# A change to a kernel

A Trainium2 kernel in raw Bass. Each change is traced through the code before it is run; then its result is given, and at the end why.

## The inputs

From the reference program:

~~~python
kernel_name = 'mk_gps_d1_gnn_r16_c44b5e'
~~~

The reference program's inputs, by name, type and shape:

~~~text
x: float32 [3125, 512]
src: int32 [53125]
dst: int32 [53125]
L0_gnn_Wq: float32 [2, 512, 512]
L0_gnn_bq: float32 [2, 512]
L0_gnn_Wk: float32 [2, 512, 512]
L0_gnn_Wv: float32 [2, 512, 512]
L0_gnn_Wo: float32 [2, 512, 512]
L0_gnn_bo: float32 [2, 512]
L0_gnn_W1: float32 [2, 128, 512]
L0_gnn_b1: float32 [2, 128]
L0_gnn_W2: float32 [2, 512, 128]
L0_gnn_b2: float32 [2, 512]
L0_gnn_g1: float32 [2, 512]
L0_gnn_beta1: float32 [2, 512]
L0_gnn_g2: float32 [2, 512]
L0_gnn_beta2: float32 [2, 512]
L0_gnn_ln_g: float32 [512]
L0_gnn_ln_b: float32 [512]
L0_mix_Wq: float32 [512, 512]
L0_mix_bq: float32 [512]
L0_mix_Wk: float32 [512, 512]
L0_mix_bk: float32 [512]
L0_mix_Wv: float32 [512, 512]
L0_mix_bv: float32 [512]
L0_mix_Wp: float32 [512, 512]
L0_mix_bp: float32 [512]
L0_ffn_Wg: float32 [512, 8]
L0_ffn_bg: float32 [8]
L0_ffn_W1: float32 [8, 512, 128]
L0_ffn_b1: float32 [8, 128]
L0_ffn_W2: float32 [8, 128, 512]
L0_ffn_b2: float32 [8, 512]
~~~

## The kernel

This version passes the check below. Parts that the changes do not touch are left out, as marked.

~~~python
import itertools
from contextlib import ExitStack
import concourse.bass as bass
from concourse import mybir
P = 128
N, D, H, DH = 3125, 512, 8, 64
NT = 25
ROWS = [min(P, N - P * t) for t in range(NT)]
CHUNKS = [(c, min(512, N - c)) for c in range(0, N, 512)]
NCK = len(CHUNKS)
NE = 53125
ET = 416
# ... lines 13 to 40 left out
GROUPS = [list(range(6 * g, min(6 * g + 6, NT))) for g in range(5)]
NODE_TILES = [list(range(4 * c, min(4 * c + 4, NT))) for c in range(NCK)]
# ... lines 43 to 45 left out
    def up(self, by=1):
        self.n += by
        return self.sem, by
# ... lines 49 to 58 left out
def build(nc, A, out):
    with ExitStack() as ctx:
# ... lines 61 to 147 left out
        const_made = sem("const_made")
        filled = sem("filled")
# ... lines 150 to 156 left out
        ln_stat, ln_var, ln_std = sem("ln_stat"), sem("ln_var"), sem("ln_std")
# ... lines 158 to 163 left out
        def fill_program():
            dve.memset(zero, 0.0).then_inc(filled, 1)
            dve.memset(Y0[:, 512 * (NT - 1):512 * NT - 256], 0.0).then_inc(filled, 1)
            dve.memset(Y0[:, 512 * NT - 256:512 * NT], 0.0).then_inc(filled, 1)
# ... lines 168 to 178 left out
        def first_loads():
# ... lines 180 to 183 left out
            sp.wait_ge(filled, 3)
# ... lines 185 to 200 left out
        def zero_part(i):
            l, q = divmod(i, 5)
# ... lines 203 to 212 left out
        def norm_x_dve(g):
            tiles = GROUPS[g]
            a, b = tiles[0], tiles[-1] + 1
            if g == 4:
                dve.wait_ge(filled, 3)
            dve.wait_ge(x_in[g], 32 if g == 4 else 16)
            for t in tiles:
                dve.bn_stats(out=st[:, 6 * t:6 * t + 6], in_=Yt0[:, t, :]).then_inc(ln_stat, 1)
            dve.wait_ge(ln_stat, b)
            for t in tiles:
                dve.bn_aggr(out=mv[:, t, :], in_=st[:, 6 * t:6 * t + 6]).then_inc(*step_v.up())
            dve.wait_ge(*step_v.now())
            dve.tensor_scalar(rs[:, a:b], mv[:, a:b, 1], EPS, None, ALU.add).then_inc(ln_var, 1)
# ... lines 226 to 228 left out
            for t in tiles:
                dve.tensor_scalar(Yt0[:, t, :], Yt0[:, t, :], mv[:, t, 0:1], rs[:, t:t + 1],
                                  ALU.subtract, ALU.mult).then_inc(xn_made, 1)
        def low_weights():
            for n in range(12):
                dve.wait_ge(w_hi, n + 1)
                dve.tensor_tensor(Wl0[:, n // 4, n % 4, :], stage[:, n % 4, :],
                                  Wh0[:, n // 4, n % 4, :].bitcast(F32), ALU.subtract).then_inc(w_lo, 1)
        def spread_act(g):
            a, b = GROUPS[g][0], GROUPS[g][-1] + 1
            act.wait_ge(ln_var, g + 1)
# ... lines 240 to 268 left out
        def index_dve():
# ... lines 270 to 295 left out
            dve.scalar_tensor_tensor(out=toL, in0=iotaT[:, :], scalar=float(ET), in1=nodeL,
                                     op0=ALU.add, op1=ALU.subtract).then_inc(*step_v.up())
# ... lines 298 to 308 left out
            dve.tensor_tensor(t0, iotaT[:, :], df_t[:, :, 0], ALU.subtract).then_inc(*step_v.up())
# ... lines 310 to 316 left out
            dve.scalar_tensor_tensor(out=fv_t, in0=df_t, scalar=FAR, in1=nf_t, op0=ALU.subtract, op1=ALU.mult
# ... lines 318 to 325 left out
            dve.tensor_tensor(t1, goes, t1, ALU.subtract).then_inc(*step_v.up())
# ... lines 327 to 332 left out
            dve.scalar_tensor_tensor(out=t0, in0=nodeL, scalar=FAR, in1=t1, op0=ALU.subtract, op1=ALU.mult
# ... lines 334 to 353 left out
            dve.scalar_tensor_tensor(out=w2, in0=w0, scalar=FAR, in1=nf_t, op0=ALU.subtract, op1=ALU.mult
# ... lines 355 to 361 left out
        def index_pe():
# ... lines 363 to 365 left out
            for i, (table, _) in enumerate(TABLES):
# ... lines 367 to 375 left out
        def index_act():
            for i, (_, to) in enumerate(TABLES):
# ... lines 378 to 380 left out
        def head_pe(u):
            if u + HEAD < NT:
                columns_pe(u + HEAD)
            if u >= NT + 2 and u % 2:
                next(index_of_pe, None)
# ... lines 386 to 398 left out
        def branch_low(n):
            dve.wait_ge(w_hi, 12 + n + 1)
            dve.tensor_tensor(Ml[:, n // 4, n % 4, :], Mraw[:, n // 4, n % 4, :],
                              Mh[:, n // 4, n % 4, :].bitcast(F32), ALU.subtract).then_inc(w_lo, 1)
        def head_dve(u):
            if u in (1, 5, 11):
                norm_x_dve({1: 2, 5: 3, 11: 4}[u])
            if u >= HEAD:
                next(index_of_dve, None)
# ... lines 408 to 414 left out
        def tail_act(u):
            if u + HEAD < NT:
                columns_act(u + HEAD)
            if u >= NT + 2 and u % 2:
                next(index_of_act, None)
            if NT + 12 <= u < NT + 24:
                branch_high(u - NT - 12)
        def head_sp(e):
            if e == 0:
                sp.wait_ge(filled, 1)
# ... lines 425 to 431 left out
        def idle(u):
            pass
        QKV_E = 3 * NT
        TURN0 = (0, 3 * NT, 5 * NT)
        def qkv_dve(l, xs, beside):
            dve.wait_ge(row_in, ROW_Q[l])
            dve.tensor_scalar(rowsb[:, 0, :], rowsb[:, 0, :], 0.125, None, ALU.mult).then_inc(*step_v.up())
            def low(u):
# ... lines 440 to 442 left out
                dve.tensor_tensor(xs[:, u % 2, 1, :, 0:r], xT[:, :, P * t:P * t + r],
                                  xs[:, u % 2, 0, :, 0:r].bitcast(F32), ALU.subtract).then_inc(x_lo, 1)
# ... lines 445 to 501 left out
        def qkv_sp(l, beside):
            for e in range(QKV_E):
                beside(e)
                t, w = divmod(e, 2) if e < 2 * NT else (e - 2 * NT, 2)
# ... lines 506 to 538 left out
        for rest in (index_of_pe, index_of_act, index_of_dve):
            for _ in rest:
                pass
# ... lines 542 to 544 left out
            WoL = under.enter_context(nc.sbuf_tensor("WoL", [P, 4, 512], F32R))
            WoH = under.enter_context(nc.sbuf_tensor("WoH", [P, 4, 512], F32R))
            WA2r = under.enter_context(nc.sbuf_tensor("WA2r", [P, 4, 512], F32R))
        WA = sb("WA", [P, 3, 4, 512])
        def agg_tensors(l):
            with ExitStack() as under:
                under.enter_context(nc.sbuf_tensor(f"under_agg{l}", [P, 12800], F32))
                hi = [under.enter_context(nc.sbuf_tensor(f"aggH{l}_{i}", [P, 4, 512], F32R)) for i in range(2)]
# ... lines 553 to 588 left out
        def crowd_views(Y):
# ... lines 590 to 594 left out
            wide = [take(HC, P + 1) for _ in range(2)] + [take(HC, P) for _ in range(4)]
            return wide, take(P, HC), take(P, HC), take(P, P), [
                take(HC, 2 * NJ).rearrange("p (j k) -> p j k", k=2) for _ in range(2)]
# ... lines 598 to 618 left out
        def out_sp(views):
# ... lines 620 to 629 left out
            for s in range(OUT * NT):
                t, k = divmod(s, OUT)
# ... lines 632 to 637 left out
        def out_pe(views):
# ... lines 639 to 647 left out
            for s in range(OUT * NT):
                t, k = divmod(s, OUT)
# ... lines 650 to 676 left out
        def out_dve(views):
# ... lines 678 to 680 left out
            for s in range(OUT * NT):
                t, k = divmod(s, OUT)
# ... lines 683 to 700 left out
        def out_act(views):
            qT, oT, qb, ob, outb, Wp = views
            yield
            for s in range(OUT * NT):
                t, k = divmod(s, OUT)
# ... lines 706 to 721 left out
        def turn_table(l):
            order = [("hot", 0), ("hot", 1), ("q", 0)]
            order += [("k", n) for n in range(LOOK[l])]
            for g in range(NQ + AGG_AT):
                b, x = divmod(g, 2)
# ... lines 727 to 779 left out
        def clear_slots(l):
# ... lines 781 to 784 left out
            last.then_inc(filled, 1)
# ... lines 786 to 857 left out
        def branch_dve():
# ... lines 859 to 861 left out
            def low(t):
                r = ROWS[t]
                dve.wait_ge(x_hi, 2 * NT + t + 1)
                dve.tensor_tensor(xs0[:, t % 2, 1, :, 0:r], xT[:, :, P * t:P * t + r],
                                  xs0[:, t % 2, 0, :, 0:r].bitcast(F32), ALU.subtract).then_inc(x_lo, 1)
# ... lines 867 to 889 left out
            def query(t):
# ... lines 891 to 899 left out
                dve.tensor_tensor(h8(q), h8(q), s.unsqueeze(2).to_broadcast([r, H, DH]), ALU.subtract).then_inc(m_neg, 1)
# ... lines 901 to 912 left out
            for i in range(2):
                dve.memset(vb[i][:, :, DH], 1.0).then_inc(filled, 1)
            dve.memset(BD, 0.0).then_inc(filled, 1)
            dve.wait_ge(row_in, 16 * 4)
            for t in range(NT):
# ... lines 918 to 922 left out
                if t == 0:
                    dve.wait_ge(filled, 6)
# ... lines 925 to 949 left out
        def attend_pool(l, begin):
# ... lines 951 to 954 left out
            else:
                pool.wait_ge(w2_mm, WO)
# ... lines 957 to 985 left out
            pool.wait_ge(filled, 7 + l)
# ... lines 987 to 1005 left out
        def attend_pe(l, side):
# ... lines 1007 to 1053 left out
            def score(n):
                g, i = divmod(n, 4)
                j, c = divmod(n, NCH)
# ... lines 1057 to 1087 left out
            for g in range(NQ + AGG_AT):
                b, x = divmod(g, 2)
                next(side, None)
                for i in range(4):
                    if 4 * g + LOOK[l] + i < ET:
                        turn_k(4 * g + LOOK[l] + i)
                    if i == 1:
                        next(side, None)
# ... lines 1096 to 1101 left out
                next(side, None)
# ... lines 1103 to 1108 left out
                next(side, None)
        def attend_dve(l, side, begin, work_free):
# ... lines 1111 to 1159 left out
            for g in range(NQ + AGG_AT):
                b, x = divmod(g, 2)
                next(side, None)
                if 4 * g + LOOK[l] + 1 < ET:
                    empty_k(4 * g + LOOK[l] + 1)
                next(side, None)
# ... lines 1166 to 1169 left out
                next(side, None)
# ... lines 1171 to 1178 left out
                next(side, None)
        def attend_act(l, side, begin, work_free):
# ... lines 1181 to 1207 left out
            act.wait_ge(filled, 7 + l)
# ... lines 1209 to 1212 left out
            for g in range(NQ + AGG_AT):
                b, x = divmod(g, 2)
                next(side, None)
                for i in (0, 2, 3):
                    if 4 * g + LOOK[l] + i < ET:
                        empty_k(4 * g + LOOK[l] + i)
                    if i == 0:
                        next(side, None)
                if x == 1 and b + 1 < NJ:
                    empty_q(b + 1)
                next(side, None)
                if 0 <= g - 1 < NQ:
                    exps_of(g - 1)
                next(side, None)
# ... lines 1227 to 1238 left out
        def crowded(l):
# ... lines 1240 to 1324 left out
            def crowd_dve():
# ... lines 1326 to 1330 left out
                for j in range(NJ):
# ... lines 1332 to 1347 left out
                    dve.tensor_tensor(sA, sA, sC, ALU.subtract).then_inc(x_dve, 1)
# ... lines 1349 to 1487 left out
        def join_dve(l):
# ... lines 1489 to 1509 left out
            dve.tensor_scalar(linkp, link, 1.0, BIG, ALU.subtract, ALU.mult).then_inc(*step_v.up())
# ... lines 1511 to 1514 left out
            dve.tensor_tensor(X, flat(fixm), Z, ALU.subtract).then_inc(exp_arg, 1)
# ... lines 1516 to 1524 left out
            dve.tensor_tensor(Z3[:, :, 1], X3[:, :, 1], Z3[:, :, 1], ALU.subtract).then_inc(*step_v.up())
            done()
            scan(W_, Z, 1, 0)
            dve.scalar_tensor_tensor(out=W_, in0=link[:, 1:SEQ + 1], scalar=1.0, in1=W_, op0=ALU.subtract, op1=ALU.mult
# ... lines 1529 to 1537 left out
            def low(i):
                k, b = divmod(i, TB)
                dve.wait_ge(part_hi, 8 * l + i + 1)
                dve.tensor_tensor(partL[0:TP, i, :], part[k][:, b, :], partH[0:TP, i, :].bitcast(F32), ALU.subtract
                                  ).then_inc(sel, 1)
            for i in range(8):
                k, b = divmod(i, TB)
# ... lines 1545 to 1555 left out
        def join_pe(l):
            if l == 0:
                setup_pe()
            for kind in range(2):
                pe.wait_ge(*next_of(jd_seen))
                src = wide[kind][:, 0:SEQ].rearrange("p (t k) -> p t k", k=2)
                for i in range(8):
                    k, b = divmod(i, TB)
# ... lines 1564 to 1566 left out
            for i in range(8):
                k, b = divmod(i, TB)
# ... lines 1569 to 1595 left out
        ag_tr, ag_ev, wo_mm, wo_add = sem("ag_tr"), sem("ag_ev"), sem("wo_mm"), sem("wo_add")
        nrm, nrm_a, coef = sem("nrm"), sem("nrm_a"), sem("coef")
        LN_FIN, LN_MOE = len(GROUPS), len(GROUPS) + 4
        w1_mm, relu, w2_mm, ff_add = sem("w1_mm"), sem("relu"), sem("w2_mm"), sem("ff_add")
        WO = 4 * NCK
# ... lines 1601 to 1609 left out
        def wo_low(l):
            for k in range(4):
                dve.wait_ge(w_hi, WO_CUT[l] + k + 1)
                dve.tensor_tensor(WoL[:, k, :], Wo[:, k, :], WoH[:, k, :].bitcast(F32), ALU.subtract).then_inc(w_lo, 1)
# ... lines 1614 to 1626 left out
        def is_normal(e, stage_no, c):
            e.wait_ge(nrm, NCK * stage_no + c + 1)
            e.wait_ge(nrm_a, NCK * stage_no + c + 1)
        def finish_pe(l):
# ... lines 1631 to 1640 left out
            for t in NODE_TILES[0]:
                turn_row(t)
            for c, (c0, cn) in enumerate(CHUNKS):
                hi, lo = aggH[c % 2], aggL[c % 2]
                cw = cn + cn % 2
                pe.wait_ge(ag_lo, NT * l + NODE_TILES[c][-1] + 1)
                for f in range(4):
                    if c:
                        pe.wait_ge(wo_add, WO * l + 4 * (c - 1) + f + 1)
# ... lines 1650 to 1656 left out
                    mm.then_inc(wo_mm, 1)
                    if c + 1 < NCK and f < len(NODE_TILES[c + 1]):
                        turn_row(NODE_TILES[c + 1][f])
            for c, (c0, cn) in enumerate(CHUNKS):
                for i in range(5):
                    e = 5 * c + i
                    bank, o = PS[e % 4], e - 4
                    if o < 0:
                        pe.wait_ge(wo_add, WO * (l + 1))
                    elif o % 5 == 0:
                        pe.wait_ge(relu, NCK * l + o // 5 + 1)
                    else:
                        pe.wait_ge(ff_add, WO * l + 4 * (o // 5) + o % 5)
                    if i == 0:
                        is_normal(pe, 2 * l, c)
                        for k in range(4):
                            mm = pe.matmul(bank[:, 0:cn], W1[:, k, :], xT[:, k, c0:c0 + cn], start=(k == 0), stop=(k == 3))
                        mm.then_inc(w1_mm, 1)
                    else:
                        if i == 1:
                            pe.wait_ge(relu, NCK * l + c + 1)
                        pe.matmul(bank[:, 0:cn], W2[:, (i - 1) * P:i * P], work[:, c % 3, 0:cn], start=True, stop=True
                                  ).then_inc(w2_mm, 1)
        def finish_act(l, meanwhile, beside_ff):
            for c, (c0, cn) in enumerate(CHUNKS):
                for t in NODE_TILES[c]:
                    r, o0 = ROWS[t], P * t - c0
                    act.wait_ge(ag_tr, NT * l + t + 1)
                    if c >= 2:
                        act.wait_ge(wo_mm, WO * l + 4 * (c - 1))
# ... lines 1687 to 1690 left out
            def normalise(c):
                c0, cn = CHUNKS[c]
                for f in range(2, 4):
                    last = act.activation(xT[:, f, c0:c0 + cn], xT[:, f, c0:c0 + cn], ACT.Identity,
                                          bias=small[:, 4 + f:5 + f], scale=small[:, f:f + 1])
                last.then_inc(nrm_a, 1)
            act.wait_ge(ln_var, LN_FIN + 2 * l + 1)
# ... lines 1698 to 1700 left out
            for c, (c0, cn) in enumerate(CHUNKS):
                if c + 1 < NCK:
                    normalise(c + 1)
                act.wait_ge(w1_mm, NCK * l + c + 1)
                if c >= 3:
                    act.wait_ge(w2_mm, WO * l + 4 * (c - 2))
                act.activation(work[:, c % 3, 0:cn], PS[5 * c % 4][:, 0:cn], ACT.Relu, bias=vec[:, C_B1 + l:C_B1 + l + 1]
                               ).then_inc(relu, 1)
                beside_ff(c)
            act.wait_ge(ln_var, LN_FIN + 2 * l + 2)
# ... lines 1711 to 1713 left out
            return (normalise(c) for c in range(1, NCK))
        def finish_dve(l, meanwhile):
            def done():
                dve.wait_ge(*step_v.now())
            def coeffs(n, cg, cb):
# ... lines 1719 to 1722 left out
                dve.tensor_scalar(sc_, mv[:, 0:4, 1], EPS, None, ALU.add).then_inc(ln_var, 1)
# ... lines 1724 to 1730 left out
                dve.tensor_tensor(off, vec[:, cb + 4 * l:cb + 4 * l + 4], off, ALU.subtract).then_inc(coef, 1)
                dve.wait_ge(coef, n)
            def normalise(c):
                c0, cn = CHUNKS[c]
                for f in range(2):
                    last = dve.tensor_scalar(xT[:, f, c0:c0 + cn], xT[:, f, c0:c0 + cn], small[:, f:f + 1],
                                             small[:, 4 + f:5 + f], ALU.mult, ALU.add)
                last.then_inc(nrm, 1)
            def low_row(t):
                r, c = ROWS[t], t // 4
                o0 = P * t - CHUNKS[c][0]
                dve.wait_ge(ag_ev, NT * l + t + 1)
                dve.tensor_tensor(aggL[c % 2][:, :, o0:o0 + r], k4(PS[4 + t % 2][:, :])[:, :, 0:r],
                                  aggH[c % 2][:, :, o0:o0 + r].bitcast(F32), ALU.subtract).then_inc(ag_lo, 1)
            wo_low(l)
            for t in NODE_TILES[0]:
                low_row(t)
            dve.wait_ge(vec_in, 16)
            for c, (c0, cn) in enumerate(CHUNKS):
                for f in range(4):
                    i = WO * l + 4 * c + f + 1
                    dve.wait_ge(wo_mm, i)
                    dve.scalar_tensor_tensor(out=xT[:, f, c0:c0 + cn], in0=PS[f][:, 0:cn],
                                             scalar=vec[:, C_BO + 4 * l + f:C_BO + 4 * l + f + 1],
                                             in1=xT[:, f, c0:c0 + cn], op0=ALU.add, op1=ALU.add).then_inc(wo_add, 1)
                    dve.wait_ge(wo_add, i)
                    dve.bn_stats(out=st4[:, f, c, :], in_=xT[:, f, c0:c0 + cn]).then_inc(*step_v.up())
                    if c + 1 < NCK and f < len(NODE_TILES[c + 1]):
                        low_row(NODE_TILES[c + 1][f])
# ... lines 1760 to 1764 left out
            for c, (c0, cn) in enumerate(CHUNKS):
                if c + 1 < NCK:
                    normalise(c + 1)
                for f in range(4):
                    i = WO * l + 4 * c + f + 1
# ... lines 1770 to 1772 left out
                    dve.scalar_tensor_tensor(out=xT[:, f, c0:c0 + cn], in0=PS[(5 * c + f + 1) % 4][:, 0:cn],
                                             scalar=vec[:, C_B2 + 4 * l + f:C_B2 + 4 * l + f + 1],
                                             in1=xT[:, f, c0:c0 + cn], op0=ALU.add, op1=ALU.add).then_inc(ff_add, 1)
                    dve.wait_ge(ff_add, i)
                    dve.bn_stats(out=st4[:, f, c, :], in_=xT[:, f, c0:c0 + cn]).then_inc(*step_v.up())
# ... lines 1778 to 1781 left out
            return (normalise(c) for c in range(2, NCK))
        def nothing(*_):
            pass
# ... lines 1785 to 1794 left out
        for side in sides:
            next(side)
# ... lines 1797 to 1800 left out
        for side in sides:
            for _ in side:
                pass
# ... lines 1804 to 1832 left out
        def cut_dve(n):
            if n < 12:
                dve.wait_ge(w_hi, 28 + n + 1)
                dve.tensor_tensor(Wl1[:, n // 4, n % 4, :], Wraw[:, n // 4, n % 4, :],
                                  Wh1[:, n // 4, n % 4, :].bitcast(F32), ALU.subtract).then_inc(w_lo, 1)
# ... lines 1838 to 1841 left out
        def x1_ready(t):
            if t % 4 == 0:
                next(later_act, None)
            is_normal(act, 1, t // 4)
        def beside_x1(u):
            if u % 4 == 0:
                next(later_dve, None)
# ... lines 1849 to 1865 left out
        def work_free1(e):
            e.wait_ge(w2_mm, WO)
# ... lines 1868 to 1878 left out
        join_dve(1)
        join_pe(1)
        join_act(1)
        join_pool(1)
# ... lines 1883 to 1889 stand in the diff
        def cut_first(n):
            if n < 8:
                act.wait_ge(wa_in, WA_IN[1] + 64)
                act.activation(W1hi[:, n // 2, 4 * (n % 2):4 * (n % 2) + 4, :],
                               W1raw[:, n // 2, 4 * (n % 2):4 * (n % 2) + 4, :], ACT.Copy).then_inc(w_hi, 1)
        def cut_second(c):
            if 2 <= c < 6:
# ... lines 1897 to 1908 stand in the diff
                                   ).then_inc(filled, 1)
        finish_sp(1, first_experts)
        finish_pe(1)
        later_act = finish_act(1, cut_first, cut_second)
# ... lines 1913 to 1915 left out
        res_mix, res_row, x2_made, xf_made = sem("res_mix"), sem("res_row"), sem("x2_made"), sem("xf_made")
        comb_made = sem("comb_made")
        h_hi, h_lo = sem("h_hi"), sem("h_lo")
        combd = dram("combd", [NCK * 8, 512])
# ... lines 1920 to 1923 left out
        xlo = [WoH, WA2r]
        q1 = qblk1[:, :, :, :].rearrange("p k b s -> p (k b s)")
        combB = [rowsb[:, 0, :], rowsb[:, 3, :], q1[:, 0:512], q1[:, 512:1024]]
        hid = [mt[:, 1536 + 512 * i:2048 + 512 * i] for i in range(2)]
        hidH = [workR[:, i, :] for i in range(3)]
        hidL = [mtR[:, i, :] for i in range(3)]
        downs, ups = [PS[0], PS[1], PS[2], PS[3]], [PS[6], PS[7]]
        UNITS, STEPS, AHEAD = 8 * NCK, 24, 4
        def turn_no(c, kind, i=0):
            n = len(NODE_TILES[c])
            return 10 * c + (i, n + i, 2 * n, 2 * n + 1)[kind]
        def turn_bank(e):
            return PS[4 + e % 2]
        def bank_free(e):
            c, i = divmod(e - 2, 10)
            n = len(NODE_TILES[c])
# ... lines 1940 to 1947 left out
        def down_no(c, x, i):
            return 32 * c + len(NODE_TILES[c]) * x + i
        def unit_done(u):
            c, x = divmod(u, 8)
            return down_no(c, x, len(NODE_TILES[c]) - 1) + 1
        def halves(c):
            tiles = NODE_TILES[c]
            return list(enumerate(tiles))[0:2], list(enumerate(tiles))[2:4]
# ... lines 1956 to 1960 left out
        def fetch_res(t):
            r, u = ROWS[t], t % 2
            if t >= 2:
                sp.wait_ge(x2_made, t - 1)
            sp.dma_start(stage[0:r, u, :], A["x"][P * t:P * t + r, :]).then_inc(x_in[u], 16)
            if t >= 2:
                sp.wait_ge(res_mix, t - 1)
            sp.dma_start(stage[0:r, 2 + u, :], mixd[P * t:P * t + r, :]).then_inc(x_in[2 + u], 16)
# ... lines 1969 to 1983 stand in the diff
                pool.tensor_tensor(stage[0:r, u, :], stage[0:r, u, :], stage[0:r, 2 + u, :], ALU.add).then_inc(res_mix, 1)
                pool.wait_ge(res_mix, t + 1)
                pool.wait_ge(row_in, 128)
                pool.tensor_tensor(stage[0:r, u, :], stage[0:r, u, :], rowsb[0:r, 2, :], ALU.add).then_inc(res_row, 1)
        def front_pe(c):
            def rows_turn(i, t):
                e, r = turn_no(c, 0, i), ROWS[t]
                is_normal(pe, 3, c)
                if e >= 2:
                    bank_free(e)
                for k in range(4):
                    mm = pe.transpose(turn_bank(e)[0:r, k * P:(k + 1) * P], xT[:, k, cols(t)], ident[:, :])
                mm.then_inc(mo_tr, 1)
            def columns_turn(i, t):
                e, r = turn_no(c, 1, i), ROWS[t]
                pe.wait_ge(xf_made, t + 1)
                bank_free(e)
                for k in range(4):
                    mm = pe.transpose(turn_bank(e)[:, k * P:k * P + r], fx[t % 4][0:r, k * P:(k + 1) * P], ident[0:r, 0:r])
                mm.then_inc(mo_tr, 1)
            first, second = halves(c)
            for s in range(STEPS):
# ... lines 2006 to 2015 stand in the diff
                    pe.wait_ge(x_lo, TURN0[2] + NODE_TILES[c][-1] + 1)
                    bank_free(e)
                    for i, t in first + second:
                        to = turn_bank(e)[0:ROWS[t], 16 * i:16 * i + 16]
                        for k in range(4):
# ... lines 2021 to 2027 stand in the diff
                    for i, t in first + second:
                        mm = pe.transpose(turn_bank(e)[0:104, P * i:P * i + ROWS[t]], combF[0:ROWS[t], i, :],
                                          ident[0:ROWS[t], 0:ROWS[t]])
                    mm.then_inc(mo_tr, 1)
                yield
        def front_act(c):
            tiles, cn = NODE_TILES[c], CHUNKS[c][1]
            a, b = tiles[0], tiles[-1] + 1
            first, second = halves(c)
            rr = P if len(tiles) == 4 else ROWS[tiles[-1]]
            for s in range(STEPS):
                if s in (0, 1):
                    for i, t in (first, second)[s]:
                        e, r = turn_no(c, 0, i), ROWS[t]
                        act.wait_ge(mo_tr, e + 1)
# ... lines 2043 to 2060 stand in the diff
                        act.wait_ge(w2_mm, OUT0 + down_no(c - 1, 0, 0) + 1)
                        act.wait_ge(ct_out, 16 * c)
                    act.activation(cTr[0:72, 0:cn], turn_bank(e)[0:72, 0:cn], ACT.Copy)
                    act.activation(cTf[96:104, 0:cn], turn_bank(e)[96:104, 0:cn], ACT.Copy).then_inc(ct_ev, 1)
                yield
        def front_dve(c):
            tiles = NODE_TILES[c]
            a, n = tiles[0], len(tiles)
            b = a + n
            rr = P if n == 4 else ROWS[tiles[-1]]
            first, second = halves(c)
            def done():
                dve.wait_ge(*step_v.now())
            def spread():
                done()
                for t in tiles:
                    dve.bn_aggr(out=mv[:, t, :], in_=st[:, 6 * t:6 * t + 6]).then_inc(*step_v.up())
                done()
                dve.tensor_scalar(rs[:, a:b], mv[:, a:b, 1], EPS, None, ALU.add).then_inc(ln_var, 1)
            def over_spread(no):
                dve.wait_ge(ln_std, LN_MOE + no)
                dve.reciprocal(rs[:, a:b], rs[:, a:b]).then_inc(*step_v.up())
            def residual(t):
                r, u = ROWS[t], t % 2
                dve.scalar_tensor_tensor(out=fx[t % 4][0:r, :], in0=fx[t % 4][0:r, :], scalar=mv[0:r, t, 0:1],
                                         in1=rowsb[0:r, 1, :], op0=ALU.subtract, op1=ALU.mult).then_inc(*step_v.up())
                done()
                dve.wait_ge(res_row, t + 1)
                if t >= 8:
                    q = t % 4
                    dve.wait_ge(st_out[q], 16 * (2 * uses(QKV_E, 4, q) + (t - 8) // 4 + 1))
                dve.scalar_tensor_tensor(out=Yt[0:r, t % 8, :], in0=fx[t % 4][0:r, :], scalar=rs[0:r, t:t + 1],
                                         in1=stage[0:r, u, :], op0=ALU.mult, op1=ALU.add).then_inc(x2_made, 1)
            def low(i, t):
# ... lines 2095 to 2098 left out
                dve.tensor_tensor(xlo[c % 2][:, :, in_chunk(t)], k4(turn_bank(turn_no(c, 1, i))[:, :])[:, :, 0:r],
                                  xTr[:, :, cols(t)].bitcast(F32), ALU.subtract).then_inc(x_lo, 1)
# ... lines 2101 to 2116 left out
            for s in range(STEPS):
                if s == 0 and c:
                    next(later_dve, None)
                if s in (2, 3):
                    for i, t in (first, second)[s - 2]:
                        dve.wait_ge(t0_ev, t + 1)
# ... lines 2123 to 2151 stand in the diff
                    dve.wait_ge(const_made, 5)
                    dve.wait_ge(vec_in, 96)
                    tt(pr_, lg[:, :, 0:8], bgr[0:rr, :].unsqueeze(1).to_broadcast([rr, n, 8]), ALU.add)
                    dve.tensor_tensor(pr_, pr_, lg[:, :, 8:16], ALU.add).then_inc(lg_read, 1)
# ... lines 2156 to 2162 stand in the diff
                    done()
# ... lines 2164 to 2176 stand in the diff
                        dve.wait_ge(mo_tr, turn_no(c - 1, 3) + 1)
                    else:
                        dve.wait_ge(filled, FILL0 + 2)
                    tt(cF[:, :, 96:104], cb_, pr_, ALU.mult)
                    dve.tensor_copy(cR[:, :, 0:9:8, :], cF[:, :, 96:104].unsqueeze(2).to_broadcast([rr, n, 2, 8])
                                    ).then_inc(*step_v.up())
                    done()
                    dve.tensor_tensor(cF[:, :, 32:40], cF[:, :, 96:104], cR[:, :, 0, :].bitcast(F32), ALU.subtract
                                      ).then_inc(comb_made, 1)
# ... lines 2186 to 2197 stand in the diff
            sp.dma_start(rowsb[:, 1, :], A["ln_g"].partition_broadcast(P)).then_inc(row_in, 16)
            sp.dma_start(rowsb[:, 2, :], A["ln_b"].partition_broadcast(P)).then_inc(row_in, 16)
            sp.wait_ge(wo_mm, 2 * WO)
            sp.dma_start(W2raw, A["EW2"].rearrange("e f o -> f e o")).then_inc(g_in, 16)
            sp.wait_ge(m_st, 16 * NT)
            fetch_res(0)
            fetch_res(1)
            sp.dma_start(wg, A["Wg"].rearrange("(k p) e -> p k e", p=P)).then_inc(vec_in, 16)
            sp.dma_start(bgr, A["bg"].partition_broadcast(P)).then_inc(vec_in, 16)
            sp.wait_ge(filled, FILL0 + 1)
            for i in range(3):
                sp.dma_start(rowsb[32 * i:32 * i + 8, 0, :], A["Eb2"]).then_inc(vec_in, 16)
            def fetch_comb(v):
                c, x = divmod(v, 8)
                cn = CHUNKS[c][1]
                if x == 0:
                    sp.wait_ge(ct_out, 16 * (c + 1))
                if v >= 4:
                    sp.wait_ge(scaled, JOIN0 + v - 3)
                elif v == 0:
                    sp.wait_ge(filled, FILL0 + B2_LOW)
                sp.dma_start(combB[v % 4][:, 0:cn], combd[v].partition_broadcast(P)[:, 0:cn]).then_inc(slot_in[v % 4], 16)
            def outputs(c):
# ... lines 2221 to 2237 stand in the diff
        def moe_pool():
# ... lines 2239 to 2247 stand in the diff
            pool.wait_ge(filled, FILL0 + WG_LOW)
# ... lines 2249 to 2258 stand in the diff
                cw = cn + cn % 2
                if u >= 2:
                    pe.wait_ge(relu, HID0 + u - 1)
                if x == 0:
                    pe.wait_ge(x_lo, TURN0[2] + NODE_TILES[c][-1] + 1)
                for k in range(4):
                    hi, lo = xTr[:, k, c0:c0 + cw], xlo[c % 2][:, k, 0:cw]
                    pe.matmul(ups[u % 2][:, 0:cw], W1lo[:, k, x, :], hi, start=(k == 0), stop=False)
# ... lines 2267 to 2278 stand in the diff
                    for i, t in enumerate(NODE_TILES[c]):
                        if c:
                            pe.wait_ge(ff_add, OUT0 + 4 * (c - 1) + i + 1)
                        pe.matmul(downs[i][0:ROWS[t], :], cTr[0:72, in_chunk(t)], b2cat[0:72, :], start=True, stop=False)
                pe.wait_ge(h_lo, u + 1)
                for i, t in enumerate(NODE_TILES[c]):
                    hi, lo = hidH[u % 3][:, in_chunk(t)], hidL[u % 3][:, in_chunk(t)]
# ... lines 2286 to 2289 left out
                    if i == 1:
                        next(ahead, None)
                next(ahead, None)
        def moe_act():
# ... lines 2294 to 2301 stand in the diff
                if u >= 2:
# ... lines 2303 to 2336 stand in the diff
        moe_pe()
        moe_act()
        moe_dve()
        area.close()
# ... lines 2341 to 2371 left out
~~~

## The check

Each version is built for the chip and then run in the instruction-level simulator with its race detector on. The run must end, and the outputs must be finite and agree with the reference within bounds. A version can fail by a data race, a semaphore race, a deadlock, NaN or inf, wrong values, a read of memory that it has not written, or a refusal by the build. The simulator fills memory that was never written with NaN and refuses most reads of bytes that still belong to an earlier tile.

## Change 1, to the kernel above

~~~diff
--- before.py
+++ after.py
@@ -1883,7 +1883,7 @@
         W1raw = Y[:, 0:4096].rearrange("p (k e f) -> p k e f", k=4, e=8)
         W2raw = G[:, 8:16, :]
         HID0, OUT0, JOIN0, CUT0, FILL0 = 2 * NCK, 2 * WO, 16, WO_CUT[1] + 4, 8
-        WG_LOW, B2_LOW = 20, 21
+        W1_LOW, WG_LOW, B2_LOW = 11, 20, 21
         def first_experts():
             for k in range(4):
                 sp.dma_start(W1raw[:, k], A["EW1"][:, k * P:(k + 1) * P, :].rearrange("e p f -> p e f")).then_inc(wa_in, 16)
@@ -1897,12 +1897,13 @@
                 act.wait_ge(g_in, 16 + 16)
                 for e in range(2 * (c - 2), 2 * (c - 1)):
                     act.activation(W2hi[:, e, :], W2raw[:, e, :], ACT.Copy).then_inc(w_hi, 1)
-        def lows_pool():
+        def first_lows():
             for n in range(8):
                 k, half = n // 2, slice(4 * (n % 2), 4 * (n % 2) + 4)
                 pool.wait_ge(w_hi, CUT0 + n + 1)
                 pool.tensor_tensor(W1lo[:, k, half, :], W1raw[:, k, half, :], W1hi[:, k, half, :].bitcast(F32), ALU.subtract
                                    ).then_inc(filled, 1)
+        def second_lows():
             for e in range(8):
                 pool.wait_ge(w_hi, CUT0 + 8 + e + 1)
                 pool.tensor_tensor(W2lo[:, e, :], W2raw[:, e, :], W2hi[:, e, :].bitcast(F32), ALU.subtract
@@ -1969,15 +1970,15 @@
         def front_sp(c):
             tiles = NODE_TILES[c]
             for s in range(STEPS):
-                if 6 <= s < 6 + len(tiles) and tiles[s - 6] + 2 < NT:
-                    fetch_res(tiles[s - 6] + 2)
-                if s == 22:
+                if 8 <= s < 8 + len(tiles) and tiles[s - 8] + 2 < NT:
+                    fetch_res(tiles[s - 8] + 2)
+                if s == 23:
                     sp.wait_ge(ct_ev, c + 1)
                     cn = CHUNKS[c][1]
                     sp.dma_start(combd[8 * c:8 * c + 8, 0:cn], cTf[96:104, 0:cn]).then_inc(ct_out, 16)
                 yield
-        def front_pool(c):
-            for t in NODE_TILES[c]:
+        def front_pool(tiles):
+            for t in tiles:
                 r, u = ROWS[t], t % 2
                 pool.wait_ge(x_in[u], 16 * (t // 2 + 2))
                 pool.wait_ge(x_in[2 + u], 16 * (t // 2 + 2))
@@ -2006,10 +2007,10 @@
                 if s in (0, 1):
                     for i, t in (first, second)[s]:
                         rows_turn(i, t)
-                if s in (13, 14):
-                    for i, t in (first, second)[s - 13]:
+                if s in (15, 16):
+                    for i, t in (first, second)[s - 15]:
                         columns_turn(i, t)
-                if s == 16:
+                if s == 18:
                     e = turn_no(c, 2)
                     if c == 0:
                         pe.wait_ge(filled, FILL0 + WG_LOW)
@@ -2021,7 +2022,7 @@
                             pe.matmul(to, xTr[:, k, cols(t)], wgcat[:, k, :], start=(k == 0), stop=False)
                             mm = pe.matmul(to, xlo[c % 2][:, k, in_chunk(t)], wgcat[:, k, :], start=False, stop=(k == 3))
                     mm.then_inc(mo_tr, 1)
-                if s == 22:
+                if s == 23:
                     e = turn_no(c, 3)
                     pe.wait_ge(comb_made, c + 1)
                     bank_free(e)
@@ -2043,18 +2044,18 @@
                         act.activation(fx[t % 4][0:r, :], turn_bank(e)[0:r, :], ACT.Copy).then_inc(t0_ev, 1)
                 if s == 2:
                     next(later_act, None)
-                if s in (4, 11):
-                    act.wait_ge(ln_var, LN_MOE + 2 * c + 1 + (s == 11))
+                if s in (4, 13):
+                    act.wait_ge(ln_var, LN_MOE + 2 * c + 1 + (s == 13))
                     act.activation(rs[:, a:b], rs[:, a:b], ACT.Sqrt).then_inc(ln_std, 1)
-                if s in (13, 14):
-                    for i, t in (first, second)[s - 13]:
+                if s in (15, 16):
+                    for i, t in (first, second)[s - 15]:
                         e, r = turn_no(c, 1, i), ROWS[t]
                         act.wait_ge(mo_tr, e + 1)
                         act.activation(xTr[:, :, cols(t)], k4(turn_bank(e)[:, :])[:, :, 0:r], ACT.Copy).then_inc(x_hi, 1)
-                if s == 18:
+                if s == 20:
                     act.wait_ge(exp_arg, 2 + c + 1)
                     act.activation(pr[0:rr, a:b, :], pr[0:rr, a:b, :], ACT.Exp).then_inc(exp_made, 1)
-                if s == 22:
+                if s == 23:
                     e = turn_no(c, 3)
                     act.wait_ge(mo_tr, e + 1)
                     if c:
@@ -2123,29 +2124,29 @@
                         dve.bn_stats(out=st[:, 6 * t:6 * t + 6], in_=fx[t % 4]).then_inc(*step_v.up())
                     if s == 3:
                         spread()
-                if s == 5:
+                if s == 7:
                     over_spread(2 * c + 1)
                     dve.wait_ge(row_in, 128)
                     done()
-                if 5 <= s < 5 + n:
-                    residual(tiles[s - 5])
-                if s in (9, 10):
-                    for i, t in (first, second)[s - 9]:
+                if 7 <= s < 7 + n:
+                    residual(tiles[s - 7])
+                if s in (11, 12):
+                    for i, t in (first, second)[s - 11]:
                         dve.wait_ge(x2_made, t + 1)
                         dve.bn_stats(out=st[:, 6 * t:6 * t + 6], in_=Yt[:, t % 8, :]).then_inc(*step_v.up())
-                    if s == 10:
+                    if s == 12:
                         spread()
-                if s == 12:
+                if s == 14:
                     over_spread(2 * c + 2)
                     done()
-                if s in (12, 13):
-                    for i, t in (first, second)[s - 12]:
+                if s in (14, 15):
+                    for i, t in (first, second)[s - 14]:
                         dve.tensor_scalar(fx[t % 4], Yt[:, t % 8, :], mv[:, t, 0:1], rs[:, t:t + 1], ALU.subtract, ALU.mult
                                           ).then_inc(xf_made, 1)
-                if s in (14, 15):
-                    for i, t in (first, second)[s - 14]:
+                if s in (16, 17):
+                    for i, t in (first, second)[s - 16]:
                         low(i, t)
-                if s == 17:
+                if s == 19:
                     e = turn_no(c, 2)
                     lg = turn_bank(e)[0:rr, 0:16 * n].rearrange("p (t e) -> p t e", e=16)
                     dve.wait_ge(mo_tr, e + 1)
@@ -2156,7 +2157,7 @@
                     dve.wait_ge(lg_read, c + 1)
                     red(pr_, ALU.max)
                     dve.tensor_tensor(pr_, pr_, wide, ALU.subtract).then_inc(exp_arg, 1)
-                if s == 19:
+                if s == 21:
                     dve.wait_ge(exp_made, 2 + c + 1)
                     red(pr_, ALU.add)
                     dve.reciprocal(one, one).then_inc(*step_v.up())
@@ -2164,13 +2165,13 @@
                     tt(pr_, pr_, wide, ALU.mult)
                     dve.tensor_copy(ta_, pr_).then_inc(*step_v.up())
                     done()
-                if s == 20:
+                if s == 21:
                     best()
                     dve.tensor_copy(cb_, tx_).then_inc(*step_v.up())
                     dve.scalar_tensor_tensor(out=ta_, in0=tx_, scalar=-4.0, in1=ta_, op0=ALU.mult, op1=ALU.add
                                              ).then_inc(*step_v.up())
                     done()
-                if s == 21:
+                if s == 22:
                     best()
                     tt(cb_, cb_, tx_, ALU.add)
                     if c:
@@ -2186,12 +2187,13 @@
                 yield
         def fronts(front):
             return itertools.chain.from_iterable(front(c) for c in range(1, NCK))
-        def start_ahead(front):
-            for _ in front(0):
-                pass
+        def advance(steps, n):
+            for _ in range(n):
+                next(steps, None)
+        def start_ahead(front, first):
+            advance(first, STEPS + 1)
             ahead = fronts(front)
-            for _ in range(AHEAD):
-                next(ahead, None)
+            advance(ahead, AHEAD)
             return ahead
         def moe_sp():
             sp.wait_ge(run_out, 32 * TB)
@@ -2221,17 +2223,18 @@
                 for t in NODE_TILES[c]:
                     sp.wait_ge(ff_add, OUT0 + t + 1)
                     sp.dma_start(out[P * t:P * t + ROWS[t], :], Yt[0:ROWS[t], t % 8, :]).then_inc(st_out[t % 4], 16)
-            ahead = start_ahead(front_sp)
+            first = front_sp(0)
+            advance(first, STEPS)
             fetch_comb(0)
+            fetch_comb(1)
+            ahead = start_ahead(front_sp, first)
             for u in range(UNITS):
                 c, x = divmod(u, 8)
-                for v in ((u + 1, u + 2) if x == 0 else (u + 2,) if x < 6 else (u + 1,) if x == 7 else ()):
-                    if v < UNITS:
-                        fetch_comb(v)
                 if x == 0 and c:
                     outputs(c - 1)
-                for _ in range(3):
-                    next(ahead, None)
+                advance(ahead, 3)
+                if u + 2 < UNITS:
+                    fetch_comb(u + 2)
             outputs(NCK - 1)
             for q in range(4):
                 sp.wait_ge(st_out[q], 16 * (2 * uses(QKV_E, 4, q) + uses(NT, 4, q)))
@@ -2239,9 +2242,13 @@
             pool.memset(rowsb[0:72, 0, :], 0.0).then_inc(filled, 1)
             pool.memset(combF[:, :, :], 0.0).then_inc(filled, 1)
             pool.memset(xTr[:, :, N:N + 1].bitcast(F32), 0.0).then_inc(filled, 1)
-            lows_pool()
+            first_lows()
+            pool.wait_ge(wo_mm, 2 * WO)
             pool.iota(tc, pattern=[[0, NT], [-1, 8]], base=8, channel_multiplier=0,
                       allow_small_or_imprecise_dtypes=True).then_inc(const_made, 1)
+            front_pool(range(2))
+            pool.wait_ge(res_row, 2)
+            second_lows()
             pool.wait_ge(w_hi, CUT0 + 17)
             pool.tensor_tensor(wgcat[:, :, 8:16], wg, wgcat[:, :, 0:8].bitcast(F32), ALU.subtract).then_inc(filled, 1)
             pool.wait_ge(w_hi, CUT0 + 18)
@@ -2249,10 +2256,8 @@
             pool.tensor_tensor(b2cat[64:72, :], rowsb[64:72, 0, :], b2cat[64:72, :].bitcast(F32), ALU.subtract
                                ).then_inc(filled, 1)
             pool.wait_ge(filled, FILL0 + B2_LOW)
-            for c in range(NCK):
-                front_pool(c)
+            front_pool(range(2, NT))
         def moe_pe():
-            ahead = start_ahead(front_pe)
             def up(u):
                 c, x = divmod(u, 8)
                 c0, cn = CHUNKS[c]
@@ -2267,12 +2272,17 @@
                     pe.matmul(ups[u % 2][:, 0:cw], W1hi[:, k, x, :], hi, start=False, stop=False)
                     mm = pe.matmul(ups[u % 2][:, 0:cw], W1hi[:, k, x, :], lo, start=False, stop=(k == 3))
                 mm.then_inc(w1_mm, 1)
+            first = front_pe(0)
+            advance(first, 19)
+            pe.wait_ge(filled, FILL0 + W1_LOW)
+            up(0)
+            up(1)
+            ahead = start_ahead(front_pe, first)
             pe.wait_ge(filled, FILL0 + B2_LOW)
-            up(0)
             for u in range(UNITS):
                 c, x = divmod(u, 8)
-                if u + 1 < UNITS:
-                    up(u + 1)
+                if u + 2 < UNITS:
+                    up(u + 2)
                 next(ahead, None)
                 if x == 0:
                     pe.wait_ge(ct_ev, c + 1)
@@ -2294,8 +2304,7 @@
             act.wait_ge(vec_in, 96)
             act.activation(wgcat[:, :, 0:8], wg, ACT.Copy).then_inc(w_hi, 1)
             act.activation(b2cat[0:72, :], rowsb[0:72, 0, :], ACT.Copy).then_inc(w_hi, 1)
-            ahead = start_ahead(front_act)
-            for u in range(UNITS):
+            def inner(u):
                 c, x = divmod(u, 8)
                 cn = CHUNKS[c][1]
                 act.wait_ge(w1_mm, HID0 + u + 1)
@@ -2303,34 +2312,46 @@
                     act.wait_ge(h_lo, u - 1)
                 act.activation(hid[u % 2][:, 0:cn], ups[u % 2][:, 0:cn], ACT.Gelu_apprx_tanh,
                                bias=vec[:, C_MB1 + x:C_MB1 + x + 1]).then_inc(relu, 1)
-                next(ahead, None)
+            first = front_act(0)
+            advance(first, 21)
+            inner(0)
+            ahead = start_ahead(front_act, first)
+            for u in range(UNITS):
+                cn = CHUNKS[u // 8][1]
                 act.wait_ge(scaled, JOIN0 + u + 1)
                 if u >= 3:
                     act.wait_ge(w2_mm, OUT0 + unit_done(u - 3))
                 act.activation(hidH[u % 3][:, 0:cn], hid[u % 2][:, 0:cn], ACT.Copy).then_inc(h_hi, 1)
                 next(ahead, None)
-                next(ahead, None)
+                if u + 1 < UNITS:
+                    inner(u + 1)
+                advance(ahead, 2)
         def moe_dve():
             def outputs(c):
                 for i, t in enumerate(NODE_TILES[c]):
                     r = ROWS[t]
                     dve.wait_ge(w2_mm, OUT0 + down_no(c, 7, i) + 1)
                     dve.tensor_tensor(Yt[0:r, t % 8, :], downs[i][0:r, :], Yt[0:r, t % 8, :], ALU.add).then_inc(ff_add, 1)
-            ahead = start_ahead(front_dve)
-            for u in range(UNITS):
-                c, x = divmod(u, 8)
-                cn = CHUNKS[c][1]
+            def weigh(u):
+                cn = CHUNKS[u // 8][1]
                 g = hid[u % 2][:, 0:cn]
                 dve.wait_ge(relu, HID0 + u + 1)
                 dve.wait_ge(slot_in[u % 4], 16 * (2 * uses(NT, 4, u % 4) + u // 4 + 1))
                 dve.tensor_tensor(g, g, combB[u % 4][:, 0:cn], ALU.mult).then_inc(scaled, 1)
-                next(ahead, None)
+            ahead = start_ahead(front_dve, front_dve(0))
+            weigh(0)
+            for u in range(UNITS):
+                c, x = divmod(u, 8)
+                cn = CHUNKS[c][1]
+                dve.wait_ge(h_hi, u + 1)
+                dve.tensor_tensor(hidL[u % 3][:, 0:cn], hid[u % 2][:, 0:cn], hidH[u % 3][:, 0:cn].bitcast(F32), ALU.subtract
+                                  ).then_inc(h_lo, 1)
                 if x == 0 and c:
                     outputs(c - 1)
-                dve.wait_ge(h_hi, u + 1)
-                dve.tensor_tensor(hidL[u % 3][:, 0:cn], g, hidH[u % 3][:, 0:cn].bitcast(F32), ALU.subtract).then_inc(h_lo, 1)
                 next(ahead, None)
-                next(ahead, None)
+                if u + 1 < UNITS:
+                    weigh(u + 1)
+                advance(ahead, 2)
             outputs(NCK - 1)
         moe_sp()
         moe_pool()
~~~

### Trace

1. The diff, in order.
 - `W1_LOW = 11` is a new threshold on `filled`.
 - `lows_pool` is split into `first_lows` (W1lo) and `second_lows` (W2lo).
 - `front_sp`: `fetch_res` moves from s=6 to s=8, the `combd` store from 22 to 23.
 - `front_pool` takes a list of tiles.
 - `front_pe`, `front_act` and `front_dve` move by one or two steps (turn banks PS[4], PS[5]; `fx`, `rs`, `xTr`, `xlo`, `pr`, `cF`). Old DVE steps 19 and 20 share s=21.
 - `start_ahead` takes a started generator.
 - `moe_sp` reorders `fetch_comb`; `moe_pool` runs tiles 0 and 1 before `second_lows`.
 - `moe_pe` runs `up` two units ahead (PS[6], PS[7]); `moe_act` and `moe_dve` gain `inner` and `weigh` one unit ahead (`hid`).

2. Do the `filled` counts still match? On Pool: three memsets (+3), eight W1 lows (+11), eight W2 lows (+19), wgcat (+20), b2cat (+21). Thresholds 11, 20 and 21 agree, and the `iota` raises `const_made`, not `filled`.

3. Is the earlier `iota` into `tc` still ordered? It used to follow `pool.wait_ge(w_hi, CUT0 + 8 + e + 1)`, behind Act's W2 cuts, behind `g_in`, whose DMA follows `sp.wait_ge(wo_mm, 2 * WO)`. The new `pool.wait_ge(wo_mm, 2 * WO)` restores the last of that chain. The bytes of `tc` are defined in left-out lines, so an alias used later than Wo cannot be tested.

4. Can tiles 0 and 1 harm raw weights? `W1raw = Y[:, 0:4096]` covers eight 512-wide rows, and `residual` writes `Yt[0:r, t % 8, :]`, whose bytes are defined in left-out lines. Residual 0 waits `res_row` 1. On Pool that increment follows the eight `first_lows`, which read W1raw. The old `filled` wait no longer stands between them. The Trainium skill's GPSIMD page says a core starts N+1 only after finishing its own share of N, so when the add is complete on all cores, every core has done its W1 reads. Act's reads of W1raw precede through `w_hi`. `second_lows` reads `G[:, 8:16, :]`, and residuals 2 and 3 still wait for Pool's later adds, after `filled` 21.

5. Prologue by engine. PE advances 19 steps, s=0..18. Its s=18 waits `FILL0 + WG_LOW`: Pool reaches 20 from Act's earlier cuts and casts, with tiles 0 and 1 fed by `fetch_res(0)` and `fetch_res(1)`, already issued by SP. It also waits `x_lo` from DVE s=16, 17. Pool's tile 2 needs `fetch_res(2)`, at SP s=8, which waits `x2_made` 1 from DVE s=7. No circle.
 PE then issues up(0), up(1) into PS[6], PS[7]. Act runs s=0..20 (exp after DVE s=19), then `inner(0)` on `w1_mm` HID0+1. DVE s=21 takes `exp_made`, s=22 raises `comb_made`; PE s=23 turns; Act s=23 raises `ct_ev`; SP s=23 stores. `advance(first, STEPS + 1)` exhausts each generator, four steps of chunk 1 follow, and DVE reaches `weigh(0)`.

6. Does `weigh(0)` find its data? SP advances 24 steps, the last being s=23, then `fetch_comb(0)` waits `ct_out` 16 and `filled` 21, protecting `rowsb[:, 0]`, which Pool's b2cat subtraction reads. No wait in that chain needs `weigh(0)`.

7. Steady state. Step n of the chained fronts (n=1 is c=1, s=0) runs in unit u as 5+3u, 6+3u or 7+3u on every engine. Could one wait on a later step elsewhere?
 - Second-half columns: s=16 is n=17, u=4. PE needs the first half's bank read by DVE `low` at the same n=17, which needs only Act s=15 (n=16). DVE's `low(4)` split precedes this and needs `h_hi` 5, from scaled 5, given in unit 3.
 - s=13 on Act is n=14, u=3, before `inner(4)`; it needs DVE s=12 (n=13), end of unit 2. DVE s=14 (n=15) follows `weigh(4)`.
 - Logits: PE s=18 is n=19, end of unit 4; DVE s=19 is n=20; Act exp n=21; DVE n=22, 23; PE and Act n=24 in unit 6. Each consumer is later.
 - Next rows turn, n=25, may need `ct_ev` from Act n=24, which follows `inner(7)`; up(7) went out in unit 5.

8. Running ahead by two on PE: up(u+2) waits `relu` HID0+u+1, so Act has read the same bank for unit u. up(8) in unit 6 needs chunk 1's `x_lo`, finished at n=18 in unit 4. Bias matmuls at u=8 wait `ct_ev` 2, raised in unit 6, and `ff_add` from DVE outputs in unit 8, which now follow `low(8)`; that split needs no PE result of unit 8.

9. Is `hid` overwritten early? `inner(u+1)` waits `h_lo` u, so unit u-1's split has finished reading that half. `hidH` waits `unit_done(u - 3)`, and the `hidL` write comes after `h_hi`. The inlined waits survive the split into `inner` and `weigh`.

10. Slots on SP: `fetch_comb(v)` waits `scaled` JOIN0+v-3, so unit v-4 has used the slot. `fetch_comb(8)` comes in SP unit 6 after its advance: 4+21 = 25 steps, past n=24, so chunk 1's store is already issued when `ct_out` 32 is awaited. `weigh(u+1)` uses a slot fetched in SP unit u-1. SP's `fetch_res` at s=8+i waits for the residual at s=7+i. The residual for tile 2 of a chunk (s=9) needs SP s=8. At c=1, u=1 that is DVE n=8, SP n=9, DVE n=10, in order. `st_out` for t=8 comes from `outputs(0)`, SP unit 8, while the residual runs at n=32, unit 9.

11. Last chunk: one tile, so `if i == 1` never fires on PE in units 48 to 55. n=144 ends chunk 6's front in unit 46, so nothing is lost. `u + 2 < UNITS` and `u + 1 < UNITS` end the prefetches at 55.

12. Merged s=21: the copy into `ta_` is followed by `done()` before `best()`; the second `best()` moves to s=22 after another `done()`. `cR` is still guarded by the earlier transpose's `mo_tr`. Every new operand is an old one issued at another time, on the same engine.

13. Weighing: no fault is met on the printed lines. The riskiest new access, if Yt shares bytes with W1raw, is the write of Yt 0, closed by `.then_inc(res_row, 1)` standing behind `first_lows` on the Pool queue. The unseen aliases of `tc` and `bank_free` leave some doubt. The forecast is a pass.

Verdict before the run: it passes the check (chance of passing: 80 in 100).

### Result

The version passed the check. It also gave the right result on a Trainium2 chip.

## Why change 1 passed

A near version failed with a data race:

~~~text
RaceCondition: Single-core race (core 0)
READ(WoL) without proper synchronization with prior op WRITE(WA) which is Pool instruction #1071, but this READ is only synchronized with Pool instructions through #1055.
Prior Instruction I-81512 :  PL Iota out=[dt.float32@WA_set+800:[[6144, 128], [1, 200]]] pattern=[[0, 25], [-1, 8]] base=8 channel_multiplier=0  update:S[const_made]++1
Current Instruction I-80461 :  PE Matmult out=[dt.float32@ps2_set:[[512, 128], [1, 512]]] in=[dt.float32r@aggH1_0_set+512:[[2048, 128], [1, 512]], dt.float32r@WoL_set+768:[[2048, 128], [1, 128]]] start_tensor_calc=False stop_tensor_calc=False tile_size=(128, 128) tile_position=(0, 0) 
~~~

From that version to this one (the hunks that bear on the fault; 12 others are left out):

~~~diff
--- before.py
+++ after.py
@@ -2244,4 +2244,5 @@
             pool.memset(xTr[:, :, N:N + 1].bitcast(F32), 0.0).then_inc(filled, 1)
             first_lows()
+            pool.wait_ge(wo_mm, 2 * WO)
             pool.iota(tc, pattern=[[0, NT], [-1, 8]], base=8, channel_multiplier=0,
                       allow_small_or_imprecise_dtypes=True).then_inc(const_made, 1)
~~~

The place most easily broken is the `iota` into `tc`. In the old order it followed the W2 subtractions. Each waited `pool.wait_ge(w_hi, CUT0 + 8 + e + 1)`, thus on Act's W2 cuts, thus on `g_in`, whose load SP issues after `sp.wait_ge(wo_mm, 2 * WO)`. Splitting `lows_pool` moves the `iota` ahead of `second_lows`, and that indirect protection goes with it.

In the hunk shown, the near version lacked only `pool.wait_ge(wo_mm, 2 * WO)` before the `iota`; the 12 other hunks that differ are not printed. Its message names the pair: I-81512, the Pool `Iota` writing WA from +800 (200 elements, to 999), and I-80461, a PE matmul reading WoL from +768 (128 elements, to 895). They share 800 to 895. The matmul, a Wo product of `finish_pe`, was ordered with Pool only through #1055, while the `iota` is #1071, so the `iota` could overwrite WoL before that matmul read it.

`WO = 4 * NCK` is 28, and each `mm.then_inc(wo_mm, 1)` fires on completion, as the skill's PSUM page states for engine-attached updates. So 56 means every layer-1 Wo matmul has ended. The deciding rule, an order by semaphore between engines that share bytes, comes from the message and the code. That `tc` lies in WA is shown only by the message.

The trace in hindsight. The forecast was right. Step 3 decided it: it found the lost chain and the wait that replaces it, leaving open which bytes `tc` shares. The near run settles that: WA from +800, over WoL. Step 13 ranked the write of Yt 0 as riskiest, in case Yt shares bytes with W1raw; no run shown settles whether it does. Steps 3, 4 and 7 leaned on left-out lines: the place of `tc`, the place of Yt, and `bank_free`. The pass shows no race from them in the simulated run.

To carry over. When a write is moved ahead of a block of waits, trace what those waits guaranteed indirectly, down to the last reader of any buffer sharing the bytes, and check that the new place waits on that reader.
